# A change to a kernel

A Trainium2 kernel in raw Bass. Each change is traced through the code before it is run; then its result is given, and at the end why.

## The inputs

From the reference program:

~~~python
kernel_name = 'mk_early_fusion_d1_tok_img512_r4_da41ed'
~~~

The reference program's inputs, by name, type and shape:

~~~text
x: float32 [128, 3, 176, 208]
txt: float32 [128, 32, 128]
L0_tok_W: float32 [128, 768]
L0_tok_b: float32 [128]
L0_tok_cls_token: float32 [1, 1, 128]
L0_tok_pos_emb: float32 [1, 144, 1]
L0_attn_We1: float32 [128, 256]
L0_attn_be1: float32 [256]
L0_attn_We2: float32 [256, 128]
L0_attn_be2: float32 [128]
L0_attn_Wk1: float32 [128, 256]
L0_attn_bk1: float32 [256]
L0_attn_Wk2: float32 [256, 128]
L0_attn_bk2: float32 [128]
L0_ffn_Wr: float32 [128, 8]
L0_ffn_W1: float32 [8, 128, 512]
L0_ffn_b1: float32 [8, 512]
L0_ffn_W2: float32 [8, 512, 128]
L0_ffn_b2: float32 [8, 128]
~~~

## The kernel

This version passes the check below.

~~~python
import concourse.bass as bass
from concourse import mybir
from contextlib import ExitStack
IMGS = 128
PATCHES = 143
TXT = 32
TOK = 1 + PATCHES + TXT
HALF = TOK // 2
D = 128
PK = 6
PAIRS = IMGS // 2
IMG_ROWS1 = 1 + PATCHES - HALF
HID = 256
DA = 64
E = 8
F = 512
FT = F // 128
CAP = 1024
CH = CAP // 128
COLS = 2 * IMGS
BLK = COLS // 128
EPS = 1e-5
TOP_BIT = 1 << 29
BITS = 30
TW = HALF + 2
def fusion_program(nc, x, txt, tok_w, tok_b, cls, pos, w_up, b_up, w_e2, b_e2, w_kq, b_kq,
                   wr, w1, b1, w2, b2, ident, upto, after, before, rank, number, out):
    f32, bf16, i32 = mybir.dt.float32, mybir.dt.bfloat16, mybir.dt.int32
    ALU = mybir.AluOpType
    ACT = mybir.ActivationFunctionType
    AX = mybir.AxisListType
    pair_rows = out.rearrange("(t m) (c p) d -> t p (m c) d", m=2, c=2)
    rows_dram = out.rearrange("i n d -> (i n) d")
    ctx = ExitStack()
    with ctx:
        def sb(name, shape, dt=f32):
            return ctx.enter_context(nc.sbuf_tensor(name, shape, dt))
        def sem(name):
            return ctx.enter_context(nc.semaphore(name))
        ident_s = sb("ident_s", [128, 128])
        upto_s = sb("upto_s", [HALF, HALF])
        after_s = sb("after_s", [HALF, HALF])
        before_s = sb("before_s", [128, 128])
        rank_s = sb("rank_s", [128, CAP])
        number_s = sb("number_s", [128, CH + BLK])
        upto_b = sb("upto_b", [HALF, HALF], bf16)
        after_b = sb("after_b", [HALF, HALF], bf16)
        ones_b = sb("ones_b", [HALF, HALF], bf16)
        ones_s = sb("ones_s", [128, 128])
        eps_s = sb("eps_s", [128, 8])
        half_s = sb("half_s", [128, 8])
        tokw_s = sb("tokw_s", [128, PK, D])
        tokb_s = sb("tokb_s", [D, 1])
        cls_s = sb("cls_s", [D, 1])
        pos_s = sb("pos_s", [HALF, 2])
        wup_s = sb("wup_s", [D, 4, 128])
        bup_s = sb("bup_s", [128, 4])
        we2_s = sb("we2_s", [128, 2, D])
        be2_s = sb("be2_s", [128, D])
        wkq_s = sb("wkq_s", [128, 2, 128])
        bkq_s = sb("bkq_s", [128, 1])
        wr_s = sb("wr_s", [D, E])
        w1_s = sb("w1_s", [D, E, F])
        b1_s = sb("b1_s", [128, E, FT])
        w2_s = sb("w2_s", [128, E, FT, D])
        b2_s = sb("b2_s", [128, E, D])
        arena = sb("arena", [128, E * CH * 128])
        taken = [0]
        def part(shape, names):
            n = 1
            for v in shape.values():
                n *= v
            taken[0] += n
            assert taken[0] <= E * CH * 128
            return arena[:, taken[0] - n:taken[0]].rearrange(f"p ({' '.join(shape)}) -> p {names}", **shape)
        xs = part(dict(a=2, k=PK, n=2 * PATCHES), "a k n")
        hT = part(dict(a=2, m=2, n=TOK), "a m n")
        h0 = sb("h0", [HALF, 2, 2, 2, D])
        st1 = sb("st1", [HALF, 4, 6])
        mv1 = sb("mv1", [HALF, 4, 2])
        rs1 = sb("rs1", [HALF, 2, 4])
        xn = sb("xn", [HALF, 4, D])
        xnT = sb("xnT", [D, 2 * TOK])
        hid = part(dict(m=4, n=2 * TOK), "m n")
        kT = sb("kT", [DA, 2 * TOK])
        qT = sb("qT", [DA, 2 * TOK])
        emb = sb("emb", [HALF, 4, D])
        nmax = sb("nmax", [HALF, 4])
        rsum = sb("rsum", [HALF, 4])
        rinv = sb("rinv", [HALF, 4])
        prob = part(dict(c=4, n=TOK), "c n")[0:HALF]
        probT = part(dict(m=2, k=2, q=TOK), "m k q")[0:HALF]
        h1 = sb("h1", [HALF, 2, 4, D])
        st2 = sb("st2", [HALF, 4, 6])
        mv2 = sb("mv2", [HALF, 4, 2])
        rs2 = sb("rs2", [HALF, 2, 4])
        xm = sb("xm", [HALF, 4, D])
        xmT = sb("xmT", [D, 2 * TOK])
        lg = sb("lg", [HALF, E, COLS])
        pe_ = sb("pe_", [HALF, E, COLS])
        lmax = sb("lmax", [HALF, E])
        gmax = sb("gmax", [E, 1])
        gdiag = sb("gdiag", [E, E])
        ngmax = sb("ngmax", [128, E])
        psum_p = sb("psum_p", [HALF, E])
        pinv = sb("pinv", [128, E])
        thr = sb("thr", [HALF, E], i32)
        cand = sb("cand", [HALF, E], i32)
        bit = sb("bit", [HALF, 1], i32)
        cnt = sb("cnt", [HALF, E])
        keep = sb("keep", [HALF, E], i32)
        passed = sb("passed", [128, CH, HALF], bf16)
        gt = sb("gt", [HALF, E, COLS], bf16)
        eq = sb("eq", [HALF, E, COLS], bf16)
        sel = sb("sel", [HALF, E, COLS], bf16)
        need = sb("need", [HALF, E])
        zero_s = sb("zero_s", [HALF, COLS])
        scan = sb("scan", [HALF, 2, COLS])
        rk = sb("rk", [HALF, 2, COLS])
        tie = sb("tie", [HALF, 2, COLS])
        table = sb("table", [128, E, BLK, TW])
        incl = sb("incl", [128, E, BLK])
        past = sb("past", [128, BLK, CAP], bf16)
        hot = sb("hot", [128, 2, BLK, CAP])
        slot = sb("slot", [128, 2, CH])
        place = sb("place", [128, 2, CH])
        row = sb("row", [128, E, CH], i32)
        g = sb("g", [128, E * CH, D])
        st3 = sb("st3", [128, 2, CH, 6])
        mv3 = sb("mv3", [128, 2, CH, 2])
        rs3 = sb("rs3", [128, 2, 2, CH])
        gT = arena[:, :].rearrange("p (c n) -> p c n", n=128)
        val = sb("val", [128, E, CH])
        act1 = hot[:, :, :, :].rearrange("p k b (f n) -> p k (b f) n", n=512)
        y = sb("y", [128, 4, 4, D])
        B = [ctx.enter_context(nc.psum_tensor(f"bank{n}", [128, 512], f32)) for n in range(8)]
        s_w = sem("weights_loaded")
        s_w2 = sem("late_weights_loaded")
        s_const = sem("constants_made")
        s_ht0 = sem("class_column_set")
        s_x = [sem("x_loaded_0"), sem("x_loaded_1")]
        s_txt = [sem("txt_loaded_0"), sem("txt_loaded_1")]
        s_proj = sem("proj_done")
        s_hT = sem("hT_ready")
        s_t0 = sem("h_turned")
        s_h0 = sem("h0_ready")
        s_st1 = sem("stats1_ready")
        s_mv1 = sem("meanvar1_ready")
        s_r1 = [sem("variance1_plus_eps"), sem("rstd1_ready")]
        s_xn = sem("xn_ready")
        s_t1 = sem("xn_turned")
        s_xnT = sem("xnT_ready")
        s_up = sem("up_done")
        s_ra = sem("relu_by_act")
        s_rd = sem("relu_by_dve")
        s_kq = sem("kq_done")
        s_k = sem("kT_ready")
        s_q = sem("qT_ready")
        s_em = sem("emb_done")
        s_emb = sem("emb_ready")
        s_sc = sem("scores_done")
        s_nm = sem("nmax_ready")
        s_exp = sem("exp_done")
        s_ta = sem("prob_turned")
        s_pa = sem("probT_by_act")
        s_pd = sem("probT_by_dve")
        s_ri = sem("rinv_ready")
        s_o = sem("attention_done")
        s_h1 = sem("h1_ready")
        s_st2 = sem("stats2_ready")
        s_mv2 = sem("meanvar2_ready")
        s_r2 = [sem("variance2_plus_eps"), sem("rstd2_ready")]
        s_xm = sem("xm_ready")
        s_t2 = sem("xm_turned")
        s_xmT = sem("xmT_ready")
        s_l = sem("logits_done")
        s_lg = sem("logits_kept")
        s_out = [sem("rows_stored_0"), sem("rows_stored_1")]
        b_lm = sem("lmax_ready")
        b_lt = sem("lmax_turned")
        b_gm = sem("gmax_steps")
        b_gb = sem("gmax_spread")
        b_ng = sem("ngmax_ready")
        b_ex = sem("p_ready")
        b_su = sem("sum_done")
        b_pi = sem("pinv_ready")
        b_in = sem("search_set")
        b_ca = sem("candidate_ready")
        b_ct = sem("counts_ready")
        b_tt = sem("totals_done")
        b_kp = sem("keep_ready")
        b_th = sem("threshold_ready")
        b_gt = sem("above_ready")
        b_eq = sem("equal_ready")
        b_nd = sem("need_ready")
        b_rk = sem("tie_ranks_done")
        b_sc = sem("scan_steps")
        b_se = sem("sel_ready")
        b_tb = sem("table_done")
        b_ta = sem("table_kept")
        b_pf = sem("first_ranks_done")
        b_fr = sem("first_ranks_kept")
        b_pa = sem("past_ready")
        b_ho = sem("hot_ready")
        b_lo = sem("lookup_done")
        b_sl = sem("slot_ready")
        b_pl = sem("place_ready")
        b_ro = sem("rows_ready")
        c_g = [sem("gathered_0"), sem("gathered_1")]
        c_st = sem("stats3_ready")
        c_mv = sem("meanvar3_ready")
        c_r = [sem("variance3_plus_eps"), sem("rstd3_ready")]
        c_xn = sem("gathered_normalised")
        c_t = sem("gathered_turned")
        c_gT = sem("gT_ready")
        c_v = sem("val_logits_done")
        c_ve = sem("val_exp_done")
        c_va = sem("val_ready")
        c_up = sem("expert_up_done")
        c_ge = sem("gelu_done")
        c_dn = sem("expert_down_done")
        c_yb = sem("y_biased")
        c_y = sem("y_ready")
        c_sc = [sem("rows_added_0"), sem("rows_added_1")]
        NW = 16
        def slot16(t, par):
            return 8 * (t - par) + 16
        def wait(eng, s, value):
            if not isinstance(value, int) or value > 0:
                eng.wait_ge(s, value)
        def steps(eng, step):
            for t in range(-2, 2):
                step(t, t % 2)
            with eng.Fori(2, PAIRS - 3, 2) as i:
                step(i, 0)
                step(i + 1, 1)
            for t in range(PAIRS - 2, PAIRS + 1):
                step(t, t % 2)
        def there(t):
            return not isinstance(t, int) or 0 <= t < PAIRS
        block = ctx.enter_context(nc.Block())
        @block.sync
        def _(sp):
            for dst, src in ((tokw_s, tok_w), (tokb_s, tok_b), (cls_s, cls), (pos_s, pos),
                             (ident_s, ident), (wup_s, w_up), (bup_s, b_up), (we2_s, w_e2),
                             (be2_s, b_e2), (wkq_s, w_kq), (bkq_s, b_kq), (wr_s, wr),
                             (upto_s, upto), (after_s, after), (before_s, before),
                             (number_s, number)):
                sp.dma_start(dst[:], src).then_inc(s_w, 16)
            def load_x(t, par):
                wait(sp, s_proj, t - 1)
                sp.dma_start(xs[:, par], x[t]).then_inc(s_x[par], 16)
            def load_txt(t, par):
                wait(sp, s_h1, t - 1)
                sp.dma_start(h0[IMG_ROWS1:HALF, par, :, 1, :], txt[t]).then_inc(s_txt[par], 16)
            def store(t, par):
                wait(sp, s_h1, t + 1)
                sp.dma_start(pair_rows[t], h1[:, par]).then_inc(s_out[par], 16)
            for t in range(2):
                load_x(t, t)
                load_txt(t, t)
            for dst, src in ((rank_s, rank), (w1_s, w1), (b1_s, b1), (w2_s, w2), (b2_s, b2)):
                sp.dma_start(dst[:], src).then_inc(s_w2, 16)
            for t in range(2):
                load_x(t + 2, t)
                store(t, t)
                load_txt(t + 2, t)
            with sp.Fori(2, PAIRS - 3, 2) as i:
                for par in range(2):
                    load_x(i + par + 2, par)
                    store(i + par, par)
                    load_txt(i + par + 2, par)
            store(PAIRS - 2, 0)
            store(PAIRS - 1, 1)
        @block.tensor
        def _(pe):
            pe.wait_ge(s_w, 16 * NW)
            pe.wait_ge(s_ht0, 1)
            def project(t, par):
                pe.wait_ge(s_x[par], slot16(t, par))
                wait(pe, s_hT, t - 1)
                wait(pe, s_lg, t - 2)
                for k in range(PK):
                    last = pe.matmul(B[par][:, 0:2 * PATCHES], tokw_s[:, k, :], xs[:, par, k, :],
                                     start=(k == 0), stop=(k == PK - 1))
                last.then_inc(s_proj, 1)
            def turn_h(t, par):
                pe.wait_ge(s_hT, t + 1)
                wait(pe, s_k, t)
                wait(pe, s_q, t)
                for m in range(2):
                    pe.transpose(B[6][0:HALF, (2 * m) * D:(2 * m + 1) * D], hT[:, par, m, 0:HALF],
                                 ident_s[:])
                    last = pe.transpose(B[6][0:IMG_ROWS1, (2 * m + 1) * D:(2 * m + 2) * D],
                                        hT[:, par, m, HALF:HALF + IMG_ROWS1], ident_s[:])
                last.then_inc(s_t0, 1)
            def turn_rows(bank, src, done):
                for c in range(4):
                    last = pe.transpose(bank[:, c * HALF:(c + 1) * HALF], src[:, c, :],
                                        ident_s[0:HALF, 0:HALF])
                last.then_inc(done, 1)
            def up(t):
                pe.wait_ge(s_xnT, t + 1)
                for m in range(4):
                    if m == 0:
                        wait(pe, s_pa, t)
                    if m == 1:
                        wait(pe, s_pd, t)
                    if m == 2:
                        pe.wait_ge(s_ra, 2 * t + 1)
                    if m == 3:
                        pe.wait_ge(s_rd, 2 * t + 1)
                    pe.matmul(B[2 + m % 2][:, 0:2 * TOK], wup_s[:, m, :], xnT[:], start=True,
                              stop=True).then_inc(s_up, 1)
            def keys(t):
                pe.wait_ge(s_ra, 2 * t + 1)
                pe.wait_ge(s_rd, 2 * t + 1)
                for m in range(2):
                    last = pe.matmul(B[6][:, 0:2 * TOK], wkq_s[:, m, :], hid[:, m, :],
                                     start=(m == 0), stop=(m == 1))
                last.then_inc(s_kq, 1)
            def embed(t):
                pe.wait_ge(s_ra, 2 * t + 2)
                pe.wait_ge(s_rd, 2 * t + 2)
                wait(pe, s_h1, t)
                for c in range(4):
                    for m in range(2):
                        last = pe.matmul(B[7][0:HALF, c * D:(c + 1) * D],
                                         hid[:, 2 + m, c * HALF:(c + 1) * HALF], we2_s[:, m, :],
                                         start=(m == 0), stop=(m == 1))
                last.then_inc(s_em, 1)
            def scores(t, m):
                if m == 0:
                    pe.wait_ge(s_k, t + 1)
                    pe.wait_ge(s_q, t + 1)
                    wait(pe, s_exp, 2 * t - 1)
                if m == 1:
                    wait(pe, s_xmT, t)
                for c in range(2):
                    at = m * TOK + c * HALF
                    last = pe.matmul(B[4 + m][0:HALF, c * TOK:(c + 1) * TOK],
                                     qT[:, at:at + HALF], kT[:, m * TOK:(m + 1) * TOK],
                                     start=True, stop=True)
                last.then_inc(s_sc, 1)
            def turn_xm(t):
                pe.wait_ge(s_xm, t + 1)
                pe.wait_ge(s_exp, 2 * t + 2)
                turn_rows(B[5], xm, s_t2)
            def logits(t, par):
                pe.wait_ge(s_xmT, t + 1)
                wait(pe, s_hT, t + 2 if not isinstance(t, int) else min(t + 2, PAIRS))
                wait(pe, s_lg, t - 1)
                for c in range(4):
                    last = pe.matmul(B[1 - par][0:HALF, 384 + c * E:384 + (c + 1) * E],
                                     xmT[:, c * HALF:(c + 1) * HALF], wr_s[:], start=True, stop=True)
                last.then_inc(s_l, 1)
            def turn_prob(t):
                for m in range(2):
                    pe.wait_ge(s_exp, 2 * t + 1 + m)
                    for kh in range(2):
                        for qh in range(2):
                            last = pe.transpose(
                                B[2 + m][0:HALF, kh * TOK + qh * HALF:kh * TOK + (qh + 1) * HALF],
                                prob[:, 2 * m + qh, kh * HALF:(kh + 1) * HALF],
                                ident_s[0:HALF, 0:HALF])
                    last.then_inc(s_ta, 1)
            def attend(t):
                pe.wait_ge(s_emb, t + 1)
                for m in range(2):
                    pe.wait_ge(s_pa if m == 0 else s_pd, t + 1)
                    for qh in range(2):
                        c = 2 * m + qh
                        for kh in range(2):
                            last = pe.matmul(B[7][0:HALF, c * D:(c + 1) * D],
                                             probT[:, m, kh, qh * HALF:(qh + 1) * HALF],
                                             emb[:, 2 * m + kh, :], start=(kh == 0), stop=(kh == 1))
                last.then_inc(s_o, 1)
            def step(t, par):
                if there(t):
                    up(t)
                    keys(t)
                    embed(t)
                if there(t - 1):
                    turn_xm(t - 1)
                if there(t):
                    scores(t, 0)
                if there(t - 1):
                    logits(t - 1, 1 - par)
                if there(t):
                    scores(t, 1)
                if there(t + 1):
                    turn_h(t + 1, 1 - par)
                if there(t + 2):
                    project(t + 2, par)
                if there(t):
                    turn_prob(t)
                if there(t + 1):
                    pe.wait_ge(s_xn, t + 2)
                    turn_rows(B[6], xn, s_t1)
                if there(t):
                    attend(t)
            steps(pe, step)
            pe.wait_ge(s_const, 2)
            pe.wait_ge(b_lm, 1)
            pe.transpose(B[0][0:E, 0:HALF], lmax[:], ident_s[0:HALF, 0:HALF]).then_inc(b_lt, 1)
            pe.wait_ge(b_gm, 2)
            pe.matmul(B[1][:, 0:E], ones_s[0:E, :], gdiag[:], start=True, stop=True).then_inc(b_gb, 1)
            pe.wait_ge(b_ex, 1)
            pe.matmul(B[2][:, 0:E], ones_s[0:HALF, :], psum_p[:], start=True, stop=True).then_inc(b_su, 1)
            with pe.Fori(1, BITS + 1) as i:
                pe.wait_ge(b_ct, i)
                pe.matmul(B[0][0:HALF, 0:E], ones_s[0:HALF, 0:HALF], cnt[:], start=True,
                          stop=True).then_inc(b_tt, 1)
            pe.wait_ge(b_ct, BITS + 1)
            pe.matmul(B[0][0:HALF, 0:E], ones_s[0:HALF, 0:HALF], cnt[:], start=True,
                      stop=True).then_inc(b_tt, 1)
            pe.wait_ge(b_eq, 1)
            for e in range(E):
                if e >= 2:
                    pe.wait_ge(b_se, e - 1)
                pe.matmul(B[2 + e % 2][0:HALF, 0:COLS], after_b[:], eq[:, e, :], start=True, stop=True)
                pe.matmul(B[4 + e % 2][0:HALF, 0:COLS], ones_b[:], eq[:, e, :], start=True,
                          stop=True).then_inc(b_rk, 1)
            for e in range(E):
                pe.wait_ge(b_se, e + 1)
                if e >= 2:
                    pe.wait_ge(b_ta, e - 1)
                for b in range(BLK):
                    last = pe.matmul(B[6 + e % 2][:, b * HALF:(b + 1) * HALF],
                                     sel[:, e, b * 128:(b + 1) * 128], upto_b[:], start=True, stop=True)
                last.then_inc(b_tb, 1)
            pe.wait_ge(b_ta, E)
            tot = table[:, :, :, HALF - 1]
            pe.matmul(B[1][:, 0:E], before_s[:], tot[:, :, 0], start=True, stop=True)
            pe.matmul(B[1][:, E:2 * E], before_s[:], tot[:, :, 1], start=True, stop=False)
            pe.matmul(B[1][:, E:2 * E], ones_s[:], tot[:, :, 0], start=False, stop=True).then_inc(b_pf, 1)
            for e in range(E):
                pe.wait_ge(b_ho, e + 1)
                if e >= 2:
                    pe.wait_ge(b_ro, e - 1)
                for c in range(CH):
                    at = 2 + 2 * (e % 2) + c // 4
                    for b in range(BLK):
                        last = pe.matmul(B[at][:, (c % 4) * 96:(c % 4) * 96 + TW],
                                         hot[:, e % 2, b, c * 128:(c + 1) * 128], table[:, e, b, :],
                                         start=(b == 0), stop=(b == BLK - 1))
                last.then_inc(b_lo, 1)
            for e in range(E):
                pe.wait_ge(c_xn, e + 1)
                for q in range(2):
                    if e >= 1:
                        pe.wait_ge(c_gT, 2 * e - 1 + q)
                    for c in range(4):
                        last = pe.transpose(B[6 + q][:, c * 128:(c + 1) * 128], g[:, e * CH + 4 * q + c, :],
                                            ident_s[:])
                    last.then_inc(c_t, 1)
                pe.wait_ge(c_gT, 2 * e + 2)
                for c in range(CH):
                    last = pe.matmul(B[0][:, e * CH + c:e * CH + c + 1], gT[:, e * CH + c, :],
                                     wr_s[:, e:e + 1], start=True, stop=True)
            last.then_inc(c_v, 1)
            pe.wait_ge(s_w2, 16 * 5)
            for n in range(2 * E + 1):
                if n < 2 * E:
                    e = n // 2
                    for f in range(FT):
                        k = n * FT + f
                        if k >= 4:
                            pe.wait_ge(c_ge, k - 3)
                        pe.matmul(B[2 + k % 4][:, :], w1_s[:, e, f * 128:(f + 1) * 128],
                                  gT[:, 4 * n:4 * n + 4, :], start=True, stop=True).then_inc(c_up, 1)
                if n >= 1:
                    o = n - 1
                    e = o // 2
                    pe.wait_ge(c_ge, FT * (o + 1))
                    if o >= 2:
                        pe.wait_ge(c_yb, o - 1)
                    for c in range(4):
                        for f in range(FT):
                            last = pe.matmul(B[6 + o % 2][:, c * D:(c + 1) * D],
                                             act1[:, o % 2, f, c * 128:(c + 1) * 128], w2_s[:, e, f, :],
                                             start=(f == 0), stop=(f == FT - 1))
                    last.then_inc(c_dn, 1)
        @block.scalar
        def _(act):
            act.wait_ge(s_w, 16 * NW)
            for par in range(2):
                for m in range(2):
                    last = act.copy(hT[:, par, m, 0:1], cls_s[:])
            last.then_inc(s_ht0, 1)
            def keep_hT(t, par):
                act.wait_ge(s_proj, t + 1)
                wait(act, s_t0, t - 1)
                act.activation(hT[:, par, :, 1:1 + PATCHES],
                               B[par][:, 0:2 * PATCHES].rearrange("p (m n) -> p m n", m=2),
                               ACT.Identity, bias=tokb_s[:]).then_inc(s_hT, 1)
            def relus(t):
                for m in range(0, 4, 2):
                    act.wait_ge(s_up, 4 * t + 1 + m)
                    wait(act, s_kq if m == 0 else s_em, t)
                    act.activation(hid[:, m, :], B[2][:, 0:2 * TOK], ACT.Relu,
                                   bias=bup_s[:, m:m + 1]).then_inc(s_ra, 1)
            def keep_k(t):
                act.wait_ge(s_kq, t + 1)
                wait(act, s_sc, 2 * t)
                act.activation(kT[:], B[6][0:DA, 0:2 * TOK], ACT.Identity,
                               bias=bkq_s[0:DA, :]).then_inc(s_k, 1)
            def keep_xmT(t):
                act.wait_ge(s_t2, t + 1)
                wait(act, s_l, t)
                act.copy(xmT[:], B[5][:, 0:2 * TOK]).then_inc(s_xmT, 1)
            def exps(t):
                for m in range(2):
                    act.wait_ge(s_nm, 2 * t + 1 + m)
                    if m == 0:
                        wait(act, s_ta, 2 * t)
                        wait(act, s_ri, t)
                    for c in range(2):
                        k = 2 * m + c
                        last = act.activation(prob[:, k, :], B[4 + m][0:HALF, c * TOK:(c + 1) * TOK],
                                              ACT.Exp, bias=nmax[:, k:k + 1],
                                              accum_out=rsum[:, k:k + 1])
                    last.then_inc(s_exp, 1)
            def keep_probT(t):
                act.wait_ge(s_ta, 2 * t + 1)
                wait(act, s_o, t)
                act.copy(probT[:, 0, :, :], B[2][0:HALF, 0:2 * TOK].rearrange("p (k q) -> p k q", k=2)
                         ).then_inc(s_pa, 1)
            def keep_xnT(t):
                act.wait_ge(s_t1, t + 1)
                wait(act, s_up, 4 * t)
                act.copy(xnT[:], B[6][:, 0:2 * TOK]).then_inc(s_xnT, 1)
            def step(t, par):
                if there(t):
                    relus(t)
                    keep_k(t)
                if there(t - 1):
                    keep_xmT(t - 1)
                if there(t):
                    exps(t)
                if there(t + 2):
                    keep_hT(t + 2, par)
                if there(t):
                    keep_probT(t)
                if there(t + 1):
                    keep_xnT(t + 1)
            steps(act, step)
            act.wait_ge(b_ng, 1)
            for e in range(E):
                last = act.activation(pe_[:, e, :], lg[:, e, :], ACT.Exp, bias=ngmax[0:HALF, e:e + 1],
                                      accum_out=psum_p[:, e:e + 1])
            last.then_inc(b_ex, 1)
            for e in range(E):
                for q in range(2):
                    act.wait_ge(c_t, 2 * e + q + 1)
                    act.copy(gT[:, e * CH + 4 * q:e * CH + 4 * q + 4, :],
                             B[6 + q][:].rearrange("p (c n) -> p c n", c=4)).then_inc(c_gT, 1)
            act.wait_ge(c_v, 1)
            for e in range(E):
                last = act.activation(val[:, e, :], B[0][:, e * CH:(e + 1) * CH], ACT.Exp,
                                      bias=ngmax[:, e:e + 1])
            last.then_inc(c_ve, 1)
            act.wait_ge(s_w2, 16 * 5)
            for n in range(2 * E):
                if n >= 2:
                    act.wait_ge(c_dn, n - 1)
                for f in range(FT):
                    k = n * FT + f
                    act.wait_ge(c_up, k + 1)
                    act.activation(act1[:, n % 2, f, :], B[2 + k % 4][:, :], ACT.Gelu,
                                   bias=b1_s[:, n // 2, f:f + 1]).then_inc(c_ge, 1)
        @block.vector
        def _(dve):
            dve.memset(ones_s[:], 1.0)
            dve.memset(ones_b[:], 1.0)
            dve.memset(half_s[:], -0.5)
            dve.memset(eps_s[:], EPS)
            dve.memset(zero_s[:], 0.0).then_inc(s_const, 1)
            dve.wait_ge(s_w, 16 * NW)
            dve.tensor_copy(upto_b[:], upto_s[:])
            dve.tensor_copy(after_b[:], after_s[:]).then_inc(s_const, 1)
            def relu(t, m):
                dve.wait_ge(s_up, 4 * t + 1 + m)
                wait(dve, s_kq if m == 1 else s_em, t)
                dve.tensor_scalar(hid[:, m, :], B[3][:, 0:2 * TOK], bup_s[:, m:m + 1], 0.0,
                                  ALU.add, ALU.max).then_inc(s_rd, 1)
            def keep_q(t):
                dve.wait_ge(s_kq, t + 1)
                wait(dve, s_sc, 2 * t)
                dve.tensor_scalar(qT[:], B[6][DA:2 * DA, 0:2 * TOK], bkq_s[DA:2 * DA, :], None,
                                  ALU.add).then_inc(s_q, 1)
            def keep_emb(t):
                dve.wait_ge(s_em, t + 1)
                dve.tensor_tensor(emb[:], B[7][0:HALF, :].rearrange("p (c d) -> p c d", c=4),
                                  be2_s[0:HALF, :].unsqueeze(1).to_broadcast([HALF, 4, D]),
                                  ALU.add).then_inc(s_emb, 1)
            def maxima(t, m):
                dve.wait_ge(s_sc, 2 * t + 1 + m)
                wait(dve, s_exp, 2 * t)
                dve.tensor_reduce(nmax[:, 2 * m:2 * m + 2],
                                  B[4 + m][0:HALF, 0:2 * TOK].rearrange("p (c k) -> p c k", c=2),
                                  AX.X, ALU.max, negate=True).then_inc(s_nm, 1)
            def keep_logits(t, par):
                dve.wait_ge(s_l, t + 1)
                dve.tensor_copy(lg[:, :, bass.ds(4 * t, 4)].rearrange("p e c -> p c e"),
                                B[1 - par][0:HALF, 384:384 + 4 * E].rearrange("p (c e) -> p c e", c=4)
                                ).then_inc(s_lg, 1)
            def stats(t, rows, st, mv, ready, s_st, s_mv, used):
                wait(dve, used, t)
                for c in range(4):
                    last = dve.bn_stats(st[:, c, :], rows[:, c, :])
                last.then_inc(s_st, 1)
                dve.wait_ge(s_const, 1)
                dve.wait_ge(s_st, t + 1)
                for c in range(4):
                    last = dve.bn_aggr(mv[:, c, :], st[:, c, :])
                last.then_inc(s_mv, 1)
            def normalise(t, n, rows, mv, rs, outs, s_r, done):
                dve.wait_ge(s_const, 1)
                dve.wait_ge(s_r, t + 1)
                for c in range(n):
                    last = dve.tensor_scalar(outs[:, c, :], rows[:, c, :], mv[:, c, 0:1],
                                             rs[:, 1, c:c + 1], ALU.subtract, ALU.mult)
                last.then_inc(done, 1)
            def normalise_h0(t, par):
                wait(dve, s_t1, t)
                normalise(t, 4, h0[:, par].rearrange("p m c d -> p (m c) d"), mv1, rs1, xn, s_r1[1], s_xn)
            def normalise_h1(t, par):
                wait(dve, s_t2, t)
                normalise(t, 4, h1[:, par], mv2, rs2, xm, s_r2[1], s_xm)
            def keep_h0(t, par):
                dve.wait_ge(s_t0, t + 1)
                turned = B[6][:, :].rearrange("p (m c d) -> p m c d", m=2, c=2)
                dve.tensor_scalar(h0[:, par, :, 0, :], turned[0:HALF, :, 0, :], pos_s[:, 0:1], None,
                                  ALU.add)
                dve.tensor_scalar(h0[0:IMG_ROWS1, par, :, 1, :], turned[0:IMG_ROWS1, :, 1, :],
                                  pos_s[0:IMG_ROWS1, 1:2], None, ALU.add).then_inc(s_h0, 1)
                dve.wait_ge(s_h0, t + 1)
                dve.wait_ge(s_txt[par], slot16(t, par))
                stats(t, h0[:, par].rearrange("p m c d -> p (m c) d"), st1, mv1, s_h0, s_st1, s_mv1,
                      s_xn)
            def keep_probT(t):
                dve.wait_ge(s_ta, 2 * t + 2)
                wait(dve, s_o, t)
                dve.tensor_copy(probT[:, 1, :, :],
                                B[3][0:HALF, 0:2 * TOK].rearrange("p (k q) -> p k q", k=2)
                                ).then_inc(s_pd, 1)
                dve.reciprocal(rinv[:], rsum[:]).then_inc(s_ri, 1)
            def residual(t, par):
                dve.wait_ge(s_o, t + 1)
                dve.wait_ge(s_ri, t + 1)
                wait(dve, s_out[par], slot16(t - 2, par))
                wait(dve, s_xm, t - 1)
                for c in range(4):
                    last = dve.scalar_tensor_tensor(out=h1[:, par, c, :], in0=B[7][0:HALF, c * D:(c + 1) * D],
                                                    scalar=rinv[:, c:c + 1], in1=h0[:, par, c // 2, c % 2, :],
                                                    op0=ALU.mult, op1=ALU.add)
                last.then_inc(s_h1, 1)
                dve.wait_ge(s_h1, t + 1)
                stats(t, h1[:, par], st2, mv2, s_h1, s_st2, s_mv2, s_xm)
            def step(t, par):
                if there(t):
                    relu(t, 1)
                if there(t - 1):
                    normalise_h1(t - 1, 1 - par)
                if there(t):
                    relu(t, 3)
                    keep_q(t)
                    keep_emb(t)
                    maxima(t, 0)
                if there(t - 1):
                    keep_logits(t - 1, 1 - par)
                if there(t):
                    maxima(t, 1)
                if there(t + 1):
                    keep_h0(t + 1, 1 - par)
                if there(t):
                    keep_probT(t)
                if there(t + 1):
                    normalise_h0(t + 1, 1 - par)
                if there(t):
                    residual(t, par)
            steps(dve, step)
            dve.wait_ge(s_lg, PAIRS)
            dve.tensor_reduce(lmax[:], lg[:], AX.X, ALU.max).then_inc(b_lm, 1)
            dve.wait_ge(b_lt, 1)
            dve.tensor_reduce(gmax[:], B[0][0:E, 0:HALF], AX.X, ALU.max).then_inc(b_gm, 1)
            dve.wait_ge(b_gm, 1)
            dve.tensor_scalar(gdiag[:], ident_s[0:E, 0:E], gmax[:], -1.0, ALU.mult, ALU.mult).then_inc(b_gm, 1)
            dve.wait_ge(b_gb, 1)
            dve.tensor_copy(ngmax[:], B[1][:, 0:E]).then_inc(b_ng, 1)
            dve.memset(thr[:], 0)
            dve.memset(cand[:], TOP_BIT)
            dve.memset(bit[:], TOP_BIT).then_inc(b_in, 1)
            dve.wait_ge(b_in, 1)
            dve.wait_ge(b_su, 1)
            dve.reciprocal(pinv[:], B[2][:, 0:E]).then_inc(b_pi, 1)
            with dve.Fori(1, BITS + 1) as i:
                for e in range(E):
                    last = dve.tensor_scalar(gt[:, e, :], pe_[:, e, :], cand[:, e:e + 1].bitcast(f32),
                                             None, ALU.is_ge, ALU.add, accum_out=cnt[:, e:e + 1])
                last.then_inc(b_ct, 1)
                dve.tensor_scalar(bit[:], bit[:], 1, None, ALU.logical_shift_right).then_inc(b_in, 1)
                dve.wait_ge(b_tt, i)
                dve.tensor_scalar(keep[:], B[0][0:HALF, 0:E], float(CAP), None, ALU.is_ge).then_inc(b_kp, 1)
                dve.wait_ge(s_const, 1)
                dve.wait_ge(b_kp, i)
                dve.copy_predicated(thr[:], keep[:], cand[:]).then_inc(b_th, 1)
                dve.wait_ge(b_th, i)
                dve.wait_ge(b_in, i + 1)
                dve.tensor_tensor(cand[:], thr[:], bit[:].to_broadcast([HALF, E]), ALU.bitwise_or
                                  ).then_inc(b_ca, 1)
                dve.wait_ge(b_ca, i)
            limit = thr[:].bitcast(f32)
            for e in range(E):
                last = dve.tensor_scalar(gt[:, e, :], pe_[:, e, :], limit[:, e:e + 1], None, ALU.is_gt,
                                         ALU.add, accum_out=cnt[:, e:e + 1])
            last.then_inc(b_ct, 1)
            for e in range(E):
                last = dve.tensor_scalar(eq[:, e, :], pe_[:, e, :], limit[:, e:e + 1], None, ALU.is_equal)
            last.then_inc(b_eq, 1)
            dve.wait_ge(b_tt, BITS + 1)
            dve.tensor_scalar(need[:], B[0][0:HALF, 0:E], -1.0, float(CAP), ALU.mult, ALU.add).then_inc(b_nd, 1)
            dve.wait_ge(b_nd, 1)
            dve.wait_ge(b_eq, 1)
            for e in range(E):
                k = e % 2
                dve.wait_ge(b_rk, e + 1)
                dve.tensor_tensor_scan(scan[:, k, :], zero_s[:], B[4 + k][0:HALF, 0:COLS], 0.0, ALU.add,
                                       ALU.add).then_inc(b_sc, 1)
                dve.wait_ge(b_sc, 3 * e + 1)
                dve.tensor_tensor(rk[:, k, :], scan[:, k, :], B[2 + k][0:HALF, 0:COLS], ALU.add).then_inc(b_sc, 1)
                dve.wait_ge(b_sc, 3 * e + 2)
                dve.scalar_tensor_tensor(out=tie[:, k, :], in0=rk[:, k, :], scalar=need[:, e:e + 1],
                                         in1=eq[:, e, :], op0=ALU.is_le, op1=ALU.mult).then_inc(b_sc, 1)
                dve.wait_ge(b_sc, 3 * e + 3)
                dve.tensor_tensor(sel[:, e, :], tie[:, k, :], gt[:, e, :], ALU.add).then_inc(b_se, 1)
            for e in range(E):
                dve.wait_ge(b_tb, e + 1)
                dve.tensor_copy(table[:, e, :, 0:HALF],
                                B[6 + e % 2][:, 0:BLK * HALF].rearrange("p (b n) -> p b n", b=BLK)
                                ).then_inc(b_ta, 1)
            dve.wait_ge(b_pf, 1)
            first = B[1][:, 0:2 * E].rearrange("p (b e) -> p e b", b=BLK)
            dve.tensor_copy(table[:, :, :, HALF], first)
            dve.tensor_copy(table[:, :, :, HALF + 1],
                            number_s[:, CH:CH + BLK].unsqueeze(1).to_broadcast([128, E, BLK]))
            dve.tensor_tensor(incl[:], table[:, :, :, HALF - 1], first, ALU.add).then_inc(b_fr, 1)
            dve.wait_ge(b_fr, 1)
            dve.wait_ge(s_w2, 16 * 5)
            def hots(e):
                k = e % 2
                if e >= 1:
                    dve.wait_ge(b_ho, e)
                if e >= 2:
                    dve.wait_ge(b_lo, e - 1)
                for b in range(BLK):
                    last = dve.tensor_scalar(past[:, b, :], rank_s[:], incl[:, e, b:b + 1], None, ALU.is_ge)
                last.then_inc(b_pa, 1)
                dve.wait_ge(b_pa, e + 1)
                for b in range(BLK):
                    last = dve.scalar_tensor_tensor(out=hot[:, k, b, :], in0=rank_s[:],
                                                    scalar=table[:, e, b, HALF:HALF + 1], in1=past[:, b, :],
                                                    op0=ALU.is_ge, op1=ALU.subtract)
                last.then_inc(b_ho, 1)
            def find_rows(e):
                k = e % 2
                dve.wait_ge(b_lo, e + 1)
                for q in range(2):
                    looked = B[2 + 2 * k + q][:, 0:384].rearrange("p (c n) -> p c n", c=4)
                    last = dve.tensor_tensor(slot[:, k, 4 * q:4 * q + 4], number_s[:, 4 * q:4 * q + 4],
                                             looked[:, :, HALF], ALU.subtract)
                last.then_inc(b_sl, 1)
                dve.wait_ge(b_sl, e + 1)
                for c in range(CH):
                    at = (c % 4) * 96
                    last = dve.tensor_scalar(passed[:, c, :], B[2 + 2 * k + c // 4][:, at:at + HALF],
                                             slot[:, k, c:c + 1], None, ALU.is_le, ALU.add,
                                             accum_out=place[:, k, c:c + 1])
                last.then_inc(b_pl, 1)
                dve.wait_ge(b_pl, e + 1)
                for q in range(2):
                    looked = B[2 + 2 * k + q][:, 0:384].rearrange("p (c n) -> p c n", c=4)
                    last = dve.scalar_tensor_tensor(out=row[:, e, 4 * q:4 * q + 4],
                                                    in0=looked[:, :, HALF + 1], scalar=float(HALF),
                                                    in1=place[:, k, 4 * q:4 * q + 4], op0=ALU.mult, op1=ALU.add)
                last.then_inc(b_ro, 1)
            def gathered_stats(e):
                k = e % 2
                dve.wait_ge(c_g[k], 16 * CH * (e // 2 + 1))
                if e >= 2:
                    dve.wait_ge(c_xn, e - 1)
                for c in range(CH):
                    last = dve.bn_stats(st3[:, k, c, :], g[:, e * CH + c, :])
                last.then_inc(c_st, 1)
                dve.wait_ge(c_st, e + 1)
                for c in range(CH):
                    last = dve.bn_aggr(mv3[:, k, c, :], st3[:, k, c, :])
                last.then_inc(c_mv, 1)
            def normalise_gathered(e):
                rows = g[:, e * CH:(e + 1) * CH, :]
                normalise(e, CH, rows, mv3[:, e % 2], rs3[:, e % 2], rows, c_r[1], c_xn)
            for e in range(E + 2):
                if e < E:
                    hots(e)
                if 1 <= e <= E:
                    find_rows(e - 1)
                if e >= 2:
                    gathered_stats(e - 2)
                    normalise_gathered(e - 2)
            dve.wait_ge(c_ve, 1)
            dve.wait_ge(b_pi, 1)
            dve.tensor_tensor(val[:], val[:], pinv[:].unsqueeze(2).to_broadcast([128, E, CH]),
                              ALU.mult).then_inc(c_va, 1)
            dve.wait_ge(c_va, 1)
            for n in range(2 * E):
                e, q = n // 2, n % 2
                dve.wait_ge(c_dn, n + 1)
                if n >= 4:
                    dve.wait_ge(c_sc[e % 2], 16 * CH * (e // 2))
                dve.tensor_tensor(y[:, n % 4], B[6 + n % 2][:].rearrange("p (c d) -> p c d", c=4),
                                  b2_s[:, e, :].unsqueeze(1).to_broadcast([128, 4, D]),
                                  ALU.add).then_inc(c_yb, 1)
                dve.wait_ge(c_yb, n + 1)
                dve.tensor_tensor(y[:, n % 4], y[:, n % 4],
                                  val[:, e, 4 * q:4 * q + 4].unsqueeze(2).to_broadcast([128, 4, D]),
                                  ALU.mult).then_inc(c_y, 1)
        @block.gpsimd
        def _(pool):
            pool.wait_ge(s_const, 1)
            def rstd(t, n, mv, rs, s_r):
                pool.tensor_tensor(rs[:, 0, :], mv[:, :, 1], eps_s[0:rs.shape[0], 0:n], ALU.add).then_inc(s_r[0], 1)
                pool.wait_ge(s_r[0], t + 1)
                pool.tensor_tensor(rs[:, 1, :], rs[:, 0, :], half_s[0:rs.shape[0], 0:n], ALU.pow).then_inc(s_r[1], 1)
            def step(t, par):
                if there(t - 1):
                    pool.wait_ge(s_mv2, t)
                    wait(pool, s_xm, t - 1)
                    rstd(t - 1, 4, mv2, rs2, s_r2)
                if there(t + 1):
                    pool.wait_ge(s_mv1, t + 2)
                    wait(pool, s_xn, t + 1)
                    rstd(t + 1, 4, mv1, rs1, s_r1)
            steps(pool, step)
            for par in range(2):
                pool.wait_ge(s_out[par], 16 * (PAIRS // 2))
            for e in range(E + 1):
                if e < E:
                    pool.wait_ge(b_ro, e + 1)
                    for c in range(CH):
                        pool.indirect_dma_start(out=g[:, e * CH + c, :], out_offset=None, in_=rows_dram,
                                                in_offset=bass.IndirectOffsetOnAxis(ap=row[:, e, c:c + 1], axis=0)
                                                ).then_inc(c_g[e % 2], 16)
                if e >= 1:
                    o = e - 1
                    pool.wait_ge(c_mv, o + 1)
                    rstd(o, CH, mv3[:, o % 2], rs3[:, o % 2], c_r)
            for k in range(2):
                pool.wait_ge(c_g[k], 16 * CH * (E // 2))
            for n in range(2 * E):
                e, q = n // 2, n % 2
                pool.wait_ge(c_y, n + 1)
                if q == 0 and e >= 1:
                    pool.wait_ge(c_sc[(e - 1) % 2], 16 * CH * ((e - 1) // 2 + 1))
                for c in range(4):
                    pool.indirect_dma_start(out=rows_dram, in_=y[:, n % 4, c, :], in_offset=None,
                                            out_offset=bass.IndirectOffsetOnAxis(
                                                ap=row[:, e, 4 * q + c:4 * q + c + 1], axis=0),
                                            compute_op=ALU.add).then_inc(c_sc[e % 2], 16)
            for k in range(2):
                pool.wait_ge(c_sc[k], 16 * CH * (E // 2))
def kernel(x, txt, L0_tok_W, L0_tok_b, L0_tok_cls_token, L0_tok_pos_emb, L0_attn_We1, L0_attn_be1,
           L0_attn_We2, L0_attn_be2, L0_attn_Wk1, L0_attn_bk1, L0_attn_Wk2, L0_attn_bk2, L0_ffn_Wr,
           L0_ffn_W1, L0_ffn_b1, L0_ffn_W2, L0_ffn_b2):
    import numpy as np
    import concourse.bacc as bacc
    from concourse.bass_utils import run_bass_kernel_spmd
    def a(v):
        return np.asarray(v)
    def tiles(v, n):
        return v.reshape((n, 128) + v.shape[1:]).swapaxes(0, 1)
    p = a(x).reshape(PAIRS, 2, 3, 11, 16, 13, 16).transpose(0, 4, 6, 2, 1, 3, 5)
    p = p.reshape(PAIRS, PK, 128, 2 * PATCHES).transpose(0, 2, 1, 3)
    pos = a(L0_tok_pos_emb).reshape(1 + PATCHES)
    pos2 = np.zeros((HALF, 2), pos.dtype)
    pos2[:, 0] = pos[:HALF]
    pos2[:IMG_ROWS1, 1] = pos[HALF:]
    w_up = np.concatenate([a(L0_attn_Wk1), a(L0_attn_We1)], 1).reshape(D, 4, 128)
    b_up = np.concatenate([a(L0_attn_bk1), a(L0_attn_be1)]).reshape(4, 128).T
    n = np.arange(128)
    ins = {
        "x": p,
        "txt": a(txt).reshape(PAIRS, 2, TXT, D).transpose(0, 2, 1, 3),
        "tok_w": tiles(a(L0_tok_W).T, PK),
        "tok_b": a(L0_tok_b).reshape(D, 1),
        "cls": a(L0_tok_cls_token).reshape(D, 1),
        "pos": pos2,
        "w_up": w_up,
        "b_up": b_up,
        "w_e2": tiles(a(L0_attn_We2), 2),
        "b_e2": np.broadcast_to(a(L0_attn_be2), (128, D)),
        "w_kq": tiles(a(L0_attn_Wk2), 2),
        "b_kq": a(L0_attn_bk2).reshape(128, 1),
        "wr": a(L0_ffn_Wr),
        "w1": a(L0_ffn_W1).transpose(1, 0, 2),
        "b1": a(L0_ffn_b1).reshape(E, FT, 128).transpose(2, 0, 1),
        "w2": a(L0_ffn_W2).reshape(E, FT, 128, D).transpose(2, 0, 1, 3),
        "b2": np.broadcast_to(a(L0_ffn_b2), (128, E, D)),
        "ident": np.eye(128, dtype=np.float32),
        "upto": (n[:HALF, None] <= n[None, :HALF]).astype(np.float32),
        "after": -(n[:HALF, None] > n[None, :HALF]).astype(np.float32),
        "before": (n[:, None] < n[None, :]).astype(np.float32),
        "rank": np.broadcast_to(np.arange(CAP, dtype=np.float32), (128, CAP)),
        "number": np.concatenate([n[:, None] + 128 * np.arange(CH)[None, :],
                                  n[:, None] + 128 * np.arange(BLK)[None, :]], 1).astype(np.float32),
    }
    ins = {"in_" + k: np.ascontiguousarray(v) for k, v in ins.items()}
    nc = bacc.Bacc("TRN2", target_bir_lowering=False, num_devices=1)
    args = [nc.dram_tensor(k, v.shape, mybir.dt.from_np(v.dtype), kind="ExternalInput").ap()
            for k, v in ins.items()]
    out = nc.dram_tensor("out", (IMGS, TOK, D), mybir.dt.float32, kind="ExternalOutput").ap()
    fusion_program(nc, *args, out)
    r = run_bass_kernel_spmd(nc, [ins], core_ids=[0])
    return r.results[0]["out"]
~~~

## The check

Each version is built for the chip and then run in the instruction-level simulator with its race detector on. The run must end, and the outputs must be finite and agree with the reference within bounds. A version can fail by a data race, a semaphore race, a deadlock, NaN or inf, wrong values, a read of memory that it has not written, or a refusal by the build. The simulator fills memory that was never written with NaN and refuses most reads of bytes that still belong to an earlier tile. The race detector takes semaphore waits and drains, with what follows from them, as order. Queue order serves between TensorE's matmuls and transposes, except in the row-tile case below; on another engine it does not order a compute instruction's write after an earlier compute instruction's read, whatever the distance. It also counts as data races, when nothing orders them, two engines on one PSUM bank and 32-partition quadrant, reads included; two matmuls from different row tiles of one tiling mode into one bank and quadrant; and two Pool instructions in which different Q7 cores both read or both write the same 16 partitions, the cores being counted from each operand's start partition. A wait on an engine's compute instruction covers its earlier compute instructions. Most reads of SBUF or PSUM bytes last written under another tensor's name are refused, padding included.

## Change 1, to the kernel above

~~~diff
--- before.py
+++ after.py
@@ -307,21 +307,20 @@
                     if m == 1:
                         wait(pe, s_pd, t)
                     if m == 2:
-                        pe.wait_ge(s_ra, 2 * t + 1)
+                        pe.wait_ge(s_ra, 3 * t + 1)
                     if m == 3:
-                        pe.wait_ge(s_rd, 2 * t + 1)
+                        pe.wait_ge(s_ra, 3 * t + 2)
                     pe.matmul(B[2 + m % 2][:, 0:2 * TOK], wup_s[:, m, :], xnT[:], start=True,
                               stop=True).then_inc(s_up, 1)
             def keys(t):
-                pe.wait_ge(s_ra, 2 * t + 1)
-                pe.wait_ge(s_rd, 2 * t + 1)
+                pe.wait_ge(s_ra, 3 * t + 2)
                 for m in range(2):
                     last = pe.matmul(B[6][:, 0:2 * TOK], wkq_s[:, m, :], hid[:, m, :],
                                      start=(m == 0), stop=(m == 1))
                 last.then_inc(s_kq, 1)
             def embed(t):
-                pe.wait_ge(s_ra, 2 * t + 2)
-                pe.wait_ge(s_rd, 2 * t + 2)
+                pe.wait_ge(s_ra, 3 * t + 3)
+                pe.wait_ge(s_rd, t + 1)
                 wait(pe, s_h1, t)
                 for c in range(4):
                     for m in range(2):
@@ -374,7 +373,7 @@
                             last = pe.matmul(B[7][0:HALF, c * D:(c + 1) * D],
                                              probT[:, m, kh, qh * HALF:(qh + 1) * HALF],
                                              emb[:, 2 * m + kh, :], start=(kh == 0), stop=(kh == 1))
-                last.then_inc(s_o, 1)
+                    last.then_inc(s_o, 1)
             def step(t, par):
                 if there(t):
                     up(t)
@@ -495,10 +494,10 @@
                                B[par][:, 0:2 * PATCHES].rearrange("p (m n) -> p m n", m=2),
                                ACT.Identity, bias=tokb_s[:]).then_inc(s_hT, 1)
             def relus(t):
-                for m in range(0, 4, 2):
+                for m in range(3):
                     act.wait_ge(s_up, 4 * t + 1 + m)
-                    wait(act, s_kq if m == 0 else s_em, t)
-                    act.activation(hid[:, m, :], B[2][:, 0:2 * TOK], ACT.Relu,
+                    wait(act, s_kq if m < 2 else s_em, t)
+                    act.activation(hid[:, m, :], B[2 + m % 2][:, 0:2 * TOK], ACT.Relu,
                                    bias=bup_s[:, m:m + 1]).then_inc(s_ra, 1)
             def keep_k(t):
                 act.wait_ge(s_kq, t + 1)
@@ -523,7 +522,7 @@
                     last.then_inc(s_exp, 1)
             def keep_probT(t):
                 act.wait_ge(s_ta, 2 * t + 1)
-                wait(act, s_o, t)
+                wait(act, s_o, 2 * t)
                 act.copy(probT[:, 0, :, :], B[2][0:HALF, 0:2 * TOK].rearrange("p (k q) -> p k q", k=2)
                          ).then_inc(s_pa, 1)
             def keep_xnT(t):
@@ -579,10 +578,10 @@
             dve.wait_ge(s_w, 16 * NW)
             dve.tensor_copy(upto_b[:], upto_s[:])
             dve.tensor_copy(after_b[:], after_s[:]).then_inc(s_const, 1)
-            def relu(t, m):
-                dve.wait_ge(s_up, 4 * t + 1 + m)
-                wait(dve, s_kq if m == 1 else s_em, t)
-                dve.tensor_scalar(hid[:, m, :], B[3][:, 0:2 * TOK], bup_s[:, m:m + 1], 0.0,
+            def relu(t):
+                dve.wait_ge(s_up, 4 * t + 4)
+                wait(dve, s_em, t)
+                dve.tensor_scalar(hid[:, 3, :], B[3][:, 0:2 * TOK], bup_s[:, 3:4], 0.0,
                                   ALU.add, ALU.max).then_inc(s_rd, 1)
             def keep_q(t):
                 dve.wait_ge(s_kq, t + 1)
@@ -641,17 +640,18 @@
                       s_xn)
             def keep_probT(t):
                 dve.wait_ge(s_ta, 2 * t + 2)
-                wait(dve, s_o, t)
+                wait(dve, s_o, 2 * t)
                 dve.tensor_copy(probT[:, 1, :, :],
                                 B[3][0:HALF, 0:2 * TOK].rearrange("p (k q) -> p k q", k=2)
                                 ).then_inc(s_pd, 1)
                 dve.reciprocal(rinv[:], rsum[:]).then_inc(s_ri, 1)
             def residual(t, par):
-                dve.wait_ge(s_o, t + 1)
                 dve.wait_ge(s_ri, t + 1)
                 wait(dve, s_out[par], slot16(t - 2, par))
                 wait(dve, s_xm, t - 1)
                 for c in range(4):
+                    if c % 2 == 0:
+                        dve.wait_ge(s_o, 2 * t + 1 + c // 2)
                     last = dve.scalar_tensor_tensor(out=h1[:, par, c, :], in0=B[7][0:HALF, c * D:(c + 1) * D],
                                                     scalar=rinv[:, c:c + 1], in1=h0[:, par, c // 2, c % 2, :],
                                                     op0=ALU.mult, op1=ALU.add)
@@ -660,11 +660,10 @@
                 stats(t, h1[:, par], st2, mv2, s_h1, s_st2, s_mv2, s_xm)
             def step(t, par):
                 if there(t):
-                    relu(t, 1)
+                    relu(t)
                 if there(t - 1):
                     normalise_h1(t - 1, 1 - par)
                 if there(t):
-                    relu(t, 3)
                     keep_q(t)
                     keep_emb(t)
                     maxima(t, 0)
@@ -674,11 +673,10 @@
                     maxima(t, 1)
                 if there(t + 1):
                     keep_h0(t + 1, 1 - par)
-                if there(t):
-                    keep_probT(t)
                 if there(t + 1):
                     normalise_h0(t + 1, 1 - par)
                 if there(t):
+                    keep_probT(t)
                     residual(t, par)
             steps(dve, step)
             dve.wait_ge(s_lg, PAIRS)
~~~

### Trace

1. The hunks in order.
- `up`: the waits before m=2 and m=3 become `s_ra >= 3t+1` and `s_ra >= 3t+2` (banks 2 and 3).
- `keys`: one wait, `s_ra >= 3t+2`. `embed`: `s_ra >= 3t+3`, `s_rd >= t+1`.
- `attend`: `last.then_inc(s_o, 1)` moves inside the m loop, so there are two increments per t.
- `relus` on ScalarE: m = 0, 1, 2, with banks 2, 3, 2 and hid[:, 0..2].
- ScalarE `keep_probT`: waits for `s_o` at 2t.
- VectorE `relu(t)`: only m=3, bank 3, hid[:, 3].
- VectorE `keep_probT`: waits for `s_o` at 2t.
- `residual`: the single `s_o` wait is replaced by one wait before c=0 (2t+1) and one before c=2 (2t+2); it reads B[7].
- VectorE `step`: one `relu(t)`; `keep_probT(t)` moves behind `normalise_h0(t + 1, ...)`.

2. Do the `s_ra` counts match? ScalarE increments three times per t. At t=0 the values are 1, 2, 3; at t=1 they are 4, 5, 6; at t=63 they are 190, 191, 192. `up(0)` m=2 waits for 1, the reader of bank 2 for m=0. m=3 waits for 2, the reader of bank 3 for m=1. `keys(0)` waits for 2, so hid[0] and hid[1] are written. `embed(0)` waits for 3 and `s_rd >= 1`, so hid[2] and hid[3] are written. At t=63 `embed` waits for 192 and 64, which are the totals. These counts close.

3. Is bank 3 safe between the two reading engines? ScalarE relu m=1 reads after `s_up >= 4t+2`. VectorE relu reads after `s_up >= 4t+4`, whose matmul followed `pe.wait_ge(s_ra, 3 * t + 2)`, so the ScalarE read has finished. `turn_prob(t)` writes bank 3 after `embed(t)` waited for `s_rd >= t+1`. The VectorE copy of bank 3 in `keep_probT(t)` is followed by `s_pd`, which `up(t+1)` m=1 waits for. ScalarE's next read of bank 3 follows that matmul. This closes.

4. Is hid overwritten too early? hid[0] and hid[1] are rewritten by ScalarE after `wait(act, s_kq if m < 2 else s_em, t)`; the key matmuls of t-1 were the only readers. hid[2] waits for `s_em >= t`, and hid[3] waits for `wait(dve, s_em, t)`. `embed(t-1)` is their reader. Closed.

5. Can the new VectorE order deadlock? In step 0 VectorE runs relu(0), keep_q, keep_emb, both maxima, keep_h0(1), normalise_h0(1), keep_probT(0), residual(0). TensorE runs up(0), keys, embed, scores, turn_h(1), project(2), turn_prob(0), then `pe.wait_ge(s_xn, 2)`, the turn of xn, and `attend(0)`. `keep_h0(1)` needs `s_t0 >= 2`, issued before turn_prob. `normalise_h0(1)` needs `s_t1 >= 1`, from step -1, and rstd from Pool, which needs `s_mv1 >= 2`. Then `keep_probT(0)` needs `s_ta >= 2`. turn_prob needs exps, which need maxima. `attend(0)` m=1 needs `s_pd >= 1`, which VectorE gives before residual. Pool in step 0 handles only t+1, since t-1 is not there. No cycle appears. In step 1 VectorE reaches relu(1) with `s_up >= 8`. up(1) needs `s_xnT >= 2`, `s_pa >= 1` and `s_pd >= 1`, all given in step 0, and `s_ra` from ScalarE alone. In a middle trip exps(t) waits for `s_ri >= t`, incremented in the VectorE step t-1. No cycle there either.

6. Are the doubled `s_o` values right? attend(0) gives 1 and 2, attend(1) gives 3 and 4, attend(63) gives 127 and 128. Both `keep_probT(t)` wait for 2t, so all of attend(t-1) has read probT; at t=1 that is 2. In `residual(t)`, c=0 waits for 2t+1 and c=2 waits for 2t+2, whose last values are 127 and 128. The counts are right, and the values of columns 0..255 are complete at 2t+1.

7. What does TensorE do while residual handles c=0 and c=1? In `attend(0)`, m=0 writes B[7][0:88, 0:256] and its last matmul brings `s_o` to 1. TensorE then waits only for `s_pd >= 1`, which VectorE gave before residual began, and writes B[7][0:88, 256:512] for m=1. VectorE, after `dve.wait_ge(s_o, 2 * t + 1 + c // 2)` with value 1, reads `B[7][0:HALF, c * D:(c + 1) * D]` for c=0 and c=1. Each access covers partitions 0 to 87, quadrants 0, 1 and 2, of the same bank.

8. Does anything else order those accesses? The other waits in `residual(0)` are `s_ri >= 1`, from VectorE itself; `s_out` at slot16(-2, 0) = 0, skipped; and `s_xm` at -1, skipped. For t=2 they are `s_out[0] >= 16` and `s_xm >= 1`, neither of which follows attend(2) m=1. In the other direction, the m=1 matmuls wait for `s_pd >= t+1`, incremented before the residual reads, and for nothing after them. `embed(t+1)` waits for `s_h1`, but that is later than both. Only c=2 waits for the second half. Thus the c=0 and c=1 reads are unordered with the m=1 writes in every trip.

9. Do disjoint columns excuse it? "PSUM — Partial Sum Buffer" in the Trainium skill says that a collision goes by bank and 32-partition quadrant, also at disjoint columns, between a TensorE write and a VectorE read. The old `dve.wait_ge(s_o, t + 1)`, after one increment at the end of attend, had kept the whole bank quiet. The per-half wait protects the data dependency but not the bank. The missing order does not depend on timing.

10. Remaining place: rsum and rinv with the later reciprocal. `exps(t+1)` waits for `s_ri >= t+1` before it rewrites rsum, and residual waits for `s_ri >= t+1` before it reads rinv. The next reciprocal follows the completion of residual, since VectorE waited for `s_h1 >= t+1` before its statistics. Closed.

11. Weighing: the relu redistribution, its counts and the moved `keep_probT` hold. The split of `s_o` lets VectorE read bank 7 while TensorE writes its second half in the same quadrants, first at t=0. No deadlock or wrong count precedes it. The forecast is a data race of the PSUM bank kind.

Verdict before the run: it fails with a data race (chance of passing: 3 in 100).

### Result

The version failed with a data race.

~~~text
PsumBankConflict: PSUM bank conflict (core 0): DVE READ(bank7) and the earlier PE WRITE(bank7) both use PSUM bank 7, partitions 0-31, and nothing orders them: the earlier instruction is PE instruction #68 and engine DVE is only synchronized with PE instructions through #64.
Prior Instruction I-236 :  PE Matmult out=[dt.float32@bank7_set+384:[[512, 88], [1, 128]]] in=[dt.float32@emb_set+384:[[512, 88], [1, 128]], dt.float32@arena_set+6864:[[8192, 88], [1, 88]]] start_tensor_calc=False stop_tensor_calc=True tile_size=(128, 128) tile_position=(0, 0)  update:S[attention_done]++1
Current Instruction I-1989 : DVE TensorScalarPtr wait:S[attention_done]>=1 out=[dt.float32@h1_set:[[1024, 88], [1, 128]]] in=[dt.float32@bank7_set:[[512, 88], [1, 128]], dt.float32@rinv_set:[[4, 88], [1, 1]], dt.float32@h0_set:[[1024, 88], [1, 128]]] op0=AluOpType.mult reverse0=False op1=AluOpType.add reverse1=False apply_transpose=False is_tensor_scalar_addr=False is_scalar_tensor_tensor=True is_tensor_tensor_scan=False negate_second_output=False 
~~~

## Trying a fix

Step 7 found it: the message's DVE read at `attention_done` >= 1 is residual's c=0, and PE #68, past #64, is attend's m=1 write to bank 7. Every bank 7 read must wait for 2t+2; the increments and other waits can stay.

~~~diff
--- before.py
+++ after.py
@@ -651,6 +651,6 @@
                 wait(dve, s_xm, t - 1)
                 for c in range(4):
-                    if c % 2 == 0:
-                        dve.wait_ge(s_o, 2 * t + 1 + c // 2)
+                    if c == 0:
+                        dve.wait_ge(s_o, 2 * t + 2)
                     last = dve.scalar_tensor_tensor(out=h1[:, par, c, :], in0=B[7][0:HALF, c * D:(c + 1) * D],
                                                     scalar=rinv[:, c:c + 1], in1=h0[:, par, c // 2, c % 2, :],
~~~

At 2t+2 both halves of `attend(t)` are complete, and `embed(t+1)` writes bank 7 only after `s_h1`, so no TensorE write can meet the residual reads. The last value is 128, the total, and both `attend` halves depend only on work before `residual`, so no deadlock follows. The remaining risk is a fault in the moved relu or `keep_probT` that the first one hid; their waits on banks 2 and 3, `hid`, `rsum` and `rinv` close. A pass is likely. Chance of passing: 95 in 100.

The patched version passed the check.

The run confirms the wait at 2t+2; the patched version was not run on a chip. "Every bank 7 read must wait for 2t+2" is too wide: `keep_emb` reads bank 7 after `s_em`, and that holds. The patch cures the fault but gives up residual's early start. The two increments of `s_o` now serve only even waits, so one increment at the end of `attend` would do as well.

## Why change 1 failed

The deciding rule is stated by the check, the message and "PSUM — Partial Sum Buffer" in the Trainium skill: for two engines, bank and 32-partition quadrant count, not columns. Before the change, one increment after both halves of `attend` and `dve.wait_ge(s_o, t + 1)` kept the residual reads off the bank until TensorE had finished.

By that page a chip is harmed too when the accesses overlap: PSUM_COLLISION, status 1004 and mostly wrong data for the colliding read. The overlap on a chip is not run.

The trace in hindsight. Step 7 decided it, with steps 8 and 9. The failing run stopped at the conflict in the first residual, so it tests the relu counts and the moved `keep_probT` at t=0 at most. The patched version keeps both unchanged and passed, which supports steps 2 to 5 in the simulator only. From step 6 it uses the even values alone.

To carry over. When a completion signal is split so that a consumer starts on half of a PSUM bank, check that the producer's remaining writes go to another bank or other quadrants, or are ordered after the consumer's reads of that half; disjoint columns of one bank do not separate TensorE from VectorE.
